# A change to a kernel

A Trainium2 kernel in raw Bass. Each change is traced through the code before it is run; then its result is given, and at the end why.

## The inputs

From the reference program:

~~~python
kernel_name = 'mk_adaln_d2_jaxref_r8_2d658a'
~~~

The reference program's inputs, by name, type and shape:

~~~text
L0_attn_x: float32 [2, 512, 256]
L0_attn_W_rvk: float32 [768, 256]
L0_attn_W_out: float32 [256, 256]
L0_attn_time_decay: float32 [256]
L0_attn_time_first: float32 [256]
L0_ffn_w_router: float32 [256, 32]
L0_ffn_corr_bias: float32 [32]
L0_ffn_gate_w: float32 [32, 256, 176]
L0_ffn_up_w: float32 [32, 256, 176]
L0_ffn_down_w: float32 [32, 176, 256]
L0_ffn_sh_gate_w: float32 [256, 352]
L0_ffn_sh_up_w: float32 [256, 352]
L0_ffn_sh_down_w: float32 [352, 256]
L0_c: float32 [2, 256]
L0_wmod: float32 [256, 1536]
L1_attn_w1: float32 [320, 256]
L1_attn_b1: float32 [320]
L1_attn_conv_w: float32 [320, 320, 4]
L1_attn_conv_b: float32 [320]
L1_attn_wa: float32 [320, 320]
L1_attn_ba: float32 [320]
L1_attn_wx: float32 [320, 320]
L1_attn_bx: float32 [320]
L1_attn_lam: float32 [320]
L1_attn_w2: float32 [256, 320]
L1_attn_b2: float32 [256]
L1_ffn_W1: float32 [1024, 256]
L1_ffn_W2: float32 [256, 1024]
L1_ffn_W3: float32 [1024, 256]
L1_c: float32 [2, 256]
L1_wmod: float32 [256, 1536]
~~~

## The kernel

This version passes the check below. Parts that the changes do not touch are left out, as marked.

~~~python
from contextlib import ExitStack
import numpy as np
import concourse.bass as bass
from concourse import mybir
F32 = mybir.dt.float32
F32R = mybir.dt.float32r
F16 = mybir.dt.float16
BF16 = mybir.dt.bfloat16
I32 = mybir.dt.int32
U32 = mybir.dt.uint32
ALU = mybir.AluOpType
ACT = mybir.ActivationFunctionType
AX = mybir.AxisListType
P = 128
B = 2
S = 512
C = 256
CT = C // P
NT = B * S // P
TB = S // P
E = 32
# ... lines 22 to 24 left out
TOPK = 6
M = 176
MH = M // 2
SHM = 2 * M
SHT = 3
SH_ROWS = [P, P, SHM - 2 * P]
# ... lines 31 to 38 left out
R_ROWS = [P, P, R - 2 * P]
# ... lines 40 to 45 left out
GATE_ORDER = ((3, 4), (0, 1, 2)), ((0, 1, 2), (3, 4))
# ... lines 47 to 51 left out
(P_TD, P_TF, P_B1, P_CB, P_BA, P_BX, P_LAM, P_C0, P_C1, P_TOK, P_J, P_ZERO) = (
    0, 2, 4, 7, 10, 13, 17, 20, 24, 28, 36, 37)
P_COLS = 40
# ... lines 55 to 70 stand in the diff
    with ExitStack() as ctx:
        def sb(name, shape, dt=F32):
            return ctx.enter_context(nc.sbuf_tensor(name, shape, dt))
        def sb_at(name, shape):
            at = -(-nc.sbuf_base // 32) * 32
            return sb(name, shape), at
        def rounded(name, at, *shape):
            return nc.alloc_sbuf_tensor_at(name, [P, *shape], F32R, offset=at)[(slice(None),) * (1 + len(shape))]
        def sem(name):
            return ctx.enter_context(nc.semaphore(name))
        bank = [ctx.enter_context(nc.psum_tensor(f"bank{i}", [P, 512], F32)) for i in range(8)]
        GUW, DNW = 4 * M, 2 * C
        DN0 = E * GUW
        arena, arena_at = sb_at("arena", [P, E * (GUW + DNW)])
        gu = arena[:, 0:DN0]
        dn = arena[0:MH, DN0:DN0 + E * DNW]
        def carve(limit, start):
            top = [start]
            def take(n, name=None):
                start = top[0]
                top[0] += n + -n % 8
                assert top[0] <= limit, (top[0], limit)
                whole = arena[:, start:start + n]
                return (whole, rounded(name, arena_at + 4 * start, n)) if name else whole
# ... lines 95 to 97 left out
        ident = con[:, K_ID:K_ID + P]
# ... lines 99 to 104 left out
        rstd = sb("rstd", [P, NT])
        mhalf = sb("mhalf", [P, NT])
# ... lines 107 to 112 stand in the diff
        shdn = sh_mem[:, CT * 2 * SHM:].rearrange("p (k n) -> p k n", k=SHT)
        router = sb("router", [P, CT, E])
        cbias = sb("cbias", [P, E])
        TW = 4 * C + 2 * C + 2 * 2 * M + 2 * C + 2 * C
        tile_mem, tile_mem_at = sb_at("tile_mem", [P, TW])
        o = 0
        xg = [tile_mem[:, o + i * C:o + (i + 1) * C] for i in range(4)]; o += 4 * C
        xgT = [tile_mem[:, o + i * C:o + (i + 1) * C] for i in range(2)]; o += 2 * C
        sil = [tile_mem[:, o + i * M:o + (i + 1) * M] for i in range(2)]; o += 2 * M
# ... lines 122 to 129 stand in the diff
        o = (SHT + 1) * S
        def temp(*shape):
# ... lines 132 to 174 left out
        EARLY = 14
        take = carve(DN0, EARLY * GUW)
        X = take(NT * C).rearrange("p (t c) -> p t c", t=NT)
        rvk = take(CT * 3 * C).rearrange("p (k n) -> p k n", k=CT)
        wout = take(CT * C).rearrange("p (k n) -> p k n", k=CT)
        sig = [take(S) for _ in range(2)]
        O = take(S + 1)
        Q = take(S + 1)
# ... lines 183 to 193 stand in the diff
        def parts(name, n, k):
            w, l = take1(n, name + "l")
            return [tiles(v, k) for v in (w, l, take1(n, name + "h")[1])]
        w1w, w1l = [tiles(v, CT) for v in take1(CT * R, "w1l")]
        o = len(CONV_K) * R
        conv_mem = take1(2 * o + (2 + RT) * SW, "conv_r")
        fhw, fhl = [tiles(v[:, 0:HT * S], HT) for v in conv_mem]
# ... lines 201 to 210 left out
        f2w, f2l = [tiles(v, HT) for v in take1(HT * C, "f2l")]
        f2t, f2h = [tiles(v, HT) for v in take1(HT * C, "f2h")]
# ... lines 213 to 219 stand in the diff
        yg_w = [m[0] if i < 2 else m for i, m in enumerate(yg_mem)]
        yg = [tiles(m, TOPK) for m in yg_w]
        rS, iS, aS, a2 = [tiles(m[:, 0:RT * S], RT) for m in yg_w]
        hsh, hsl = [tiles(m[1][:, 0:RT * S], RT) for m in yg_mem[0:2]]
        x_r = rounded("x_r", hT_at, CT, 2 * S)
        xh, xl, xw = x_r[:, :, 0:S], x_r[:, :, S:2 * S], hT[:, :, S:2 * S]
        hc = tiles(sh_mem[:, 0:RT * S], RT)
# ... lines 227 to 234 left out
        par_in, rvk_in, wout_in, route_in, sh_in = [sem(n) for n in (
            "par_in", "rvk_in", "wout_in", "route_in", "sh_in")]
        wm0_in = [sem(f"wm0_in{n}") for n in range(3)]
        x_in_s = [sem(f"x_in{b}") for b in range(B)]
        gu_early, gu_late, dn_in = sem("gu_early"), sem("gu_late"), sem("dn_in")
        quads_ready = sem("quads_ready")
        mod_out = [sem(f"mod_out{i}") for i in range(2)]
        modB_in = [sem(f"modB_in{i}") for i in range(2)]
# ... lines 243 to 247 left out
        wm1_in, w1_in, conv_in, gate_in, w2_in, f13_in, f2_in, out_out = [sem(n) for n in (
            "wm1_in", "w1_in", "conv_in", "gate_in", "w2_in", "f13_in", "f2_in", "out_out")]
        act_step, dve_step, pool_step = sem("act_step"), sem("dve_step"), sem("pool_step")
        silc_ready = sem("silc_ready")
        modps_done = sem("modps_done")
        modrow_ready = sem("modrow_ready")
        modT_done = sem("modT_done")
        modcol_ready = sem("modcol_ready")
# ... lines 256 to 258 left out
        hT_ready = sem("hT_ready")
        rvk_done = sem("rvk_done")
        exparg_ready, exp_ready = sem("exparg_ready"), sem("exp_ready")
# ... lines 262 to 267 stand in the diff
        x_done = sem("x_done")
        logit_done, score_ready = sem("logit_done"), sem("score_ready")
# ... lines 270 to 295 left out
        def counter(eng, s):
            n = [0]
            def step(ins):
                ins.then_inc(s, 1)
                n[0] += 1
                return n[0]
            def settle(k=None):
                eng.wait_ge(s, n[0] if k is None else k)
# ... lines 304 to 309 left out
        def _(sp_):
            sp_.dma_start(par[:, :], small).then_inc(par_in, 16)
            sp_.dma_start(con[:, :], consts).then_inc(par_in, 16)
            xv = x_in.rearrange("(t p) c -> p t c", p=P)
# ... lines 314 to 343 stand in the diff
            for b in range(B):
                sp_.wait_ge(x_done, b + 1)
                sp_.dma_start(x1_dram[:, b * TB * C:(b + 1) * TB * C],
                              X[:, b * TB:(b + 1) * TB, :].rearrange("p t c -> p (t c)")).then_inc(x1_out, 16)
# ... lines 348 to 361 left out
            def pick(t):
                src = y_dram.rearrange("(k t p) c -> t p k c", k=TOPK + 1, p=P)[t, :, 1:TOPK + 1, :]
                sp_.dma_start(yg[t % YG], src).then_inc(yg_in[t % YG], 16)
# ... lines 365 to 371 left out
            sp_.wait_ge(mod_out[1], 16)
# ... lines 373 to 375 left out
            for b in range(B):
                src = mod_dram[b:b + 1, GA * C:(GA + 1) * C].to_broadcast([P, C])
                sp_.dma_start(ga1[:, b, :], src).then_inc(modB_in[1], 16)
# ... lines 379 to 381 left out
            for b in range(B):
                src = mod_dram[b:b + 1, GB * C:(GB + 1) * C].to_broadcast([P, C])
                sp_.dma_start(gb1[:, b, :], src).then_inc(modB_in[1], 16)
# ... lines 385 to 389 left out
                sp_.wait_ge(x_done, 2 * B + b + 1)
                sp_.dma_start(ov[:, b * TB:(b + 1) * TB, :], X2[:, b * TB:(b + 1) * TB, :]).then_inc(out_out, 16)
# ... lines 392 to 410 stand in the diff
                    for h in range(CT):
                        j = CT * n + h
                        mm = pe.transpose(bank[at][:, B * j:B * (j + 1)], row[:, j * P:(j + 1) * P], ident[0:B, 0:B])
                mm.then_inc(modT_done, 1)
            def transposes(n, b, wait_free, banks=(0, 1)):
                pe.wait_ge(norm_ready, n + 1)
                if wait_free is not None:
                    pe.wait_ge(*wait_free)
                for c in range(CT):
                    for t in range(TB):
                        mm = pe.transpose(bank[banks[c]][:, t * P:(t + 1) * P], norm[:, b * TB + t, c * P:(c + 1) * P], ident)
                    mm.then_inc(normT_done, 1)
            def token_rows(b):
                for t in range(TB):
                    for c in range(CT):
                        mm = pe.transpose(bank[ROW_BANKS[b][t // 2]][:, (t % 2) * C + c * P:(t % 2) * C + (c + 1) * P],
                                          hT[:, c, b * S + t * P:b * S + (t + 1) * P], ident)
                mm.then_inc(h2T_done, 1)
# ... lines 429 to 432 left out
            def project(b, banks):
                for t in range(TB):
                    for k in range(CT):
                        mm = pe.matmul(bank[banks[t // 2]][:, (t % 2) * C:(t % 2 + 1) * C],
                                       hT[:, k, b * S + t * P:b * S + (t + 1) * P], wg[b][:, k, :],
                                       start=False, stop=(k == CT - 1), skip_group_check=True)
                    if t == 1:
                        mm.then_inc(half_done, 1)
# ... lines 441 to 476 stand in the diff
                project(b, RES_BANKS[b])
            pe.wait_ge(route_in, 32)
            for b in range(B):
# ... lines 480 to 482 left out
                pe.wait_ge(hT_ready, CT * (B + b + 1))
                for t in range(b * TB, (b + 1) * TB):
                    for k in range(CT):
                        mm = pe.matmul(bank[6][:, t * E:(t + 1) * E], hT[:, k, t * P:(t + 1) * P], router[:, k, :],
                                       start=(k == 0), stop=(k == CT - 1))
            mm.then_inc(logit_done, 1)
            def shared_in(b, parts):
                for m, h in (divmod(i, 2) for i in parts):
                    c0 = h * SHM + m * P
                    for k in range(CT):
                        mm = pe.matmul(bank[2 + 2 * m + h][0:SH_ROWS[m], :], shgu[:, k, c0:c0 + SH_ROWS[m]],
                                       hT[:, k, b * S:(b + 1) * S], start=(k == 0), stop=(k == CT - 1))
                    mm.then_inc(shps_done, 1)
            def shared_out(b, banks, ts):
                for t in ts:
                    for k in range(SHT):
                        mm = pe.matmul(bank[banks[t // 2]][:, (t % 2) * C:(t % 2 + 1) * C],
                                       sh_hid[0:SH_ROWS[k], k, t * P:(t + 1) * P], shdn[0:SH_ROWS[k], k, :],
                                       start=(k == 0), stop=(k == SHT - 1))
                if ts[-1] == TB - 1:
                    mm.then_inc(shy_done, 1)
# ... lines 504 to 507 left out
            pe.wait_ge(modcol_ready, 3)
# ... lines 509 to 518 left out
            mm.then_inc(rank_done, 1)
# ... lines 520 to 522 left out
            pe.transpose(bank[1][0:1, 256:256 + SLOT_TILES], ej[:, :], ident[0:SLOT_TILES, 0:SLOT_TILES]).then_inc(ejT_done, 1)
# ... lines 524 to 723 left out
        def _(act):
            step, settle = counter(act, act_step)
            act.wait_ge(par_in, 32)
            act.activation(silc[:, :], par[:, P_C0:P_C0 + 8], ACT.Silu).then_inc(silc_ready, 1)
# ... lines 728 to 730 left out
            def modulated(n, b, layer, sh, sc, banks=(0, 1)):
                if n in (0, 2, 4):
                    act.wait_ge(modcol_ready, n // 2 + 1)
                if layer == 1:
                    for dst, done in (([xh[:, c, :] for c in range(CT)], hT_ready),
                                      ([xw[:, c, :] for c in range(CT)], hT_whole)):
                        for c in range(CT):
                            if done is hT_ready:
                                act.wait_ge(normT_done, CT * n + c + 1)
                            act.activation(dst[c], bank[banks[c]][:, :], ACT.Identity,
                                           bias=modcol[:, layer, CT * sh + c, b:b + 1],
                                           scale=modcol[:, layer, CT * sc + c, b:b + 1]).then_inc(done, 1)
                    return
                for c in range(CT):
                    act.wait_ge(normT_done, CT * n + c + 1)
                    dst = hT[:, c, b * S:(b + 1) * S]
                    act.activation(dst, bank[banks[c]][:, :], ACT.Identity, bias=modcol[:, layer, CT * sh + c, b:b + 1],
                                   scale=modcol[:, layer, CT * sc + c, b:b + 1]).then_inc(hT_ready, 1)
            def exps(u):
                r, m = rz[u % 2], mz[u % 2]
                act.wait_ge(exparg_ready, 3 * u + 1)
                act.activation(t1[u % 2], t1[u % 2], ACT.Exp, bias=wneg[:, u % CT:u % CT + 1]).then_inc(exp_ready, 1)
                act.wait_ge(exparg_ready, 3 * u + 2)
                act.activation(t2[u % 2], t2[u % 2], ACT.Exp).then_inc(exp_ready, 1)
                act.wait_ge(exparg_ready, 3 * u + 3)
                over = step(act.activation(r, m, ACT.Relu))
                step(act.activation(m, m, ACT.Relu, scale=-1.0))
                settle(over)
                act.activation(r, r, ACT.Exp, scale=-1.0).then_inc(exp_ready, 1)
                settle()
                act.activation(m, m, ACT.Exp, scale=-1.0).then_inc(exp_ready, 1)
# ... lines 762 to 767 left out
            def inverses(u):
                act.wait_ge(den_ready, u + 1)
# ... lines 770 to 789 stand in the diff
            act.wait_ge(modT_done, 3)
            for sh, sc in ((SA, CA), (SB, CB)):
                w = CT * B
                dst = modcol[:, 1, :, :].rearrange("p j b -> p (j b)")
                act.activation(dst[:, w * sh:w * (sh + 1)], bank[4][:, w * sh:w * (sh + 1)], ACT.Copy)
                ins = act.activation(dst[:, w * sc:w * (sc + 1)], bank[4][:, w * sc:w * (sc + 1)], ACT.Identity, bias=1.0)
            ins.then_inc(modcol_ready, 1)
            def keep_x(b):
                act.wait_ge(norm_ready, B + b + 1)
                for h in range(2):
                    t0 = b * TB + 2 * h
                    ins = act.activation(X[:, t0:t0 + 2, :].rearrange("p t c -> p (t c)"), bank[RES_BANKS[b][h]][:, :], ACT.Copy)
                ins.then_inc(x_done, 1)
# ... lines 803 to 805 left out
            def token_rows(b):
                act.wait_ge(h2T_done, b + 1)
                for h in range(2):
                    t0 = b * TB + 2 * h
                    ins = act.activation(norm[:, t0:t0 + 2, :].rearrange("p t c -> p (t c)"), bank[ROW_BANKS[b][h]][:, :], ACT.Copy)
                ins.then_inc(h2_ready, 1)
# ... lines 812 to 826 left out
            def shared_copy(b, banks):
                act.wait_ge(shy_done, b + 1)
                if b == 0:
                    act.wait_ge(h2_out, 16 * B)
                for h in range(2):
# ... lines 832 to 837 stand in the diff
                v = onehot_j[:, t % TB * TOPK:(t % TB + 1) * TOPK, :]
                act.activation(v, v, ACT.Copy, scale=par[:, P_TOK + t:P_TOK + t + 1]).then_inc(tile_token_ready, 1)
            shared_copy(0, (2, 3))
            def copy_x(q, r):
                act.wait_ge(tx_done, 4 * q + (r + 1))
                act.activation(xgT[r % 2], bank[r % 2][:, 0:C], ACT.Copy).then_inc(xgT_ready, 1)
# ... lines 844 to 859 left out
            def weight_high(h, whole, loaded, done):
                act.wait_ge(*loaded)
                act.activation(h, whole, ACT.Copy).then_inc(done, 1)
# ... lines 863 to 878 left out
            def recur_hidden(b):
                if b:
                    act.wait_ge(conv_done, RT)
                for dst, done in ((h1h, h1_ready), (h1w, h1_whole)):
                    for m in range(RT):
# ... lines 884 to 891 left out
                        ins.then_inc(done, 1)
# ... lines 893 to 916 left out
            def decays(b):
                act.wait_ge(gates_ready, 2 * RT * (b + 1))
                act.wait_ge(sp_ready, 1)
                for dst, row, done in ((a2, 5, a2_ready), (aS, 4, a_ready)):
                    for m in range(RT):
                        n = R_ROWS[m]
                        act.activation(dst[0:n, m, :], rS[0:n, m, :], ACT.Exp, scale=sp[0:n, row, m:m + 1]).then_inc(done, 1)
            def roots(b):
                act.wait_ge(a2min_ready, 2 * (b + 1))
                for v in (a2[:, 0:2, :], a2[0:64, 2, :]):
                    act.activation(v, v, ACT.Sqrt, bias=1.0, scale=-1.0).then_inc(mult_ready, 1)
            def recur_high(b):
                for m in range(RT):
                    n = R_ROWS[m]
                    act.wait_ge(hs_ready, RT * b + m + 1)
                    act.activation(hsh[0:n, m, :], iS[0:n, m, :], ACT.Copy).then_inc(hs_high, 1)
            def ffn_high(b, h):
                n = HT * b + h
                act.wait_ge(fhid_ready, n + 1)
                act.activation(fhh[:, h, :], fhw[:, h, :], ACT.Copy).then_inc(fhid_high, 1)
# ... lines 937 to 972 left out
        def _(pool):
            step, settle = counter(pool, pool_step)
            def inverse_root(n):
                ts = slice((n % B) * TB, (n % B + 1) * TB)
                pool.wait_ge(ve_ready, n + 1)
                if n == 0:
                    pool.wait_ge(mhalf_ready, 1)
# ... lines 980 to 1009 stand in the diff
                if j >= 4:
                    pool.wait_ge(tx_done, j - 3)
# ... lines 1012 to 1042 left out
            for v in h1l + h1h:
                for cols in (slice(0, PAD), slice(PAD - 2 + S, SW)):
                    ins = pool.tensor_copy(v[:, cols], zero.to_broadcast([P, cols.stop - cols.start]))
            ins.then_inc(pads_ready, 1)
# ... lines 1047 to 1050 left out
        def _(dve):
            step, settle = counter(dve, dve_step)
            tt, ts_, stt = dve.tensor_tensor, dve.tensor_scalar, dve.scalar_tensor_tensor
# ... lines 1054 to 1067 left out
            step(ts_(didx[:, :], didx[:, :], par[:, P_J:P_J + 1], None, ALU.add))
            def mod_cols(layer, pairs, n):
                dve.wait_ge(modT_done, n + 1)
                for sh, sc in pairs:
                    w = CT * B
                    dst = modcol[:, layer, :, :].rearrange("p j b -> p (j b)")
# ... lines 1074 to 1086 stand in the diff
                return X[:, t, :]
            def x_sum(t):
# ... lines 1089 to 1092 left out
            def sum_stats(b):
                for t in range(TB):
# ... lines 1095 to 1101 stand in the diff
                    for t in tiles:
                        norm_stats(t, src)
                settle()
                for t in tiles:
# ... lines 1106 to 1117 stand in the diff
                for h in range(2):
                    step(tt(tmp[h].rearrange("p (t c) -> p t c", t=2),
                            bank[banks[h]][:, :].rearrange("p (t c) -> p t c", t=2), g, ALU.mult))
                settle()
                for h in range(2):
                    v = x[:, b * TB + 2 * h:b * TB + 2 * h + 2, :]
# ... lines 1124 to 1143 stand in the diff
                dve.wait_ge(rvk_done, RVK_COUNT[u][0])
                if u == 0:
                    dve.wait_ge(act_step, 2)
                else:
                    dve.wait_ge(exparg_ready, 3 * u)
                step(dve.tensor_tensor_scan(O[:, 1:S + 1], wneg[:, c:c + 1].to_broadcast([P, S]), k, START,
                                            ALU.add, ALU.max))
                settle()
                tt(t1[u % 2], O[:, 0:S], O[:, 1:S + 1], ALU.subtract).then_inc(exparg_ready, 1)
                tt(t2[u % 2], k, O[:, 1:S + 1], ALU.subtract).then_inc(exparg_ready, 1)
                stt(mz[u % 2], k, par[:, P_TF + c:P_TF + c + 1], O[:, 0:S], ALU.add, ALU.subtract)\
                    .then_inc(exparg_ready, 1)
            def sums(u):
# ... lines 1157 to 1169 left out
                tt(r, r, m, ALU.add).then_inc(den_ready, 1)
                tt(m, m, v, ALU.mult).then_inc(v_used, 1)
                dve.wait_ge(v_used, u + 1)
                step(tt(a2_, a2_, m, ALU.add))
            def outputs(u):
# ... lines 1175 to 1177 left out
                step(tt(r, r, inv, ALU.mult))
                settle()
                step(stt(inv, r, -2.0, inv, ALU.add, ALU.mult))
                dve.wait_ge(sig_ready, u + 1)
                step(tt(num, num, sig[u % 2], ALU.mult))
# ... lines 1183 to 1191 stand in the diff
            outputs(1)
            sums(2)
# ... lines 1194 to 1196 left out
            sum_stats(0)
            outputs(3)
# ... lines 1199 to 1206 stand in the diff
            step(tt(sfc, scores[:, :, :], cbias[:, :].unsqueeze(1).to_broadcast([P, NT, E]), ALU.add))
            settle()
# ... lines 1209 to 1246 left out
            def shared_hidden(b, ms):
                for m in ms:
# ... lines 1249 to 1252 left out
                    tt(sh_hid[0:k, m, :], sh_sil[0:k, :], bank[3 + 2 * m][0:k, :], ALU.mult).then_inc(shhid_ready, 1)
            dve.wait_ge(mod_out[1], 16)
# ... lines 1255 to 1319 left out
            def tile_hidden(q, r):
                dve.wait_ge(sil_ready, 4 * q + (r + 1))
                tt(hid[r % 2], sil[r % 2], bank[2 + r % 2][:, M:2 * M], ALU.mult).then_inc(hid_ready, 1)
# ... lines 1323 to 1351 left out
            def weight_low(l, whole, h, rounded, done):
                dve.wait_ge(*rounded)
                low_part(l, whole, h).then_inc(done, 1)
# ... lines 1355 to 1367 left out
            def decay_rates():
                dve.wait_ge(act_step, 6)
                step(tt(sp[:, 3, :], sp[:, 3, :], sp[:, 1, :], ALU.add))
                settle()
# ... lines 1372 to 1377 stand in the diff
                        acc = shared_y[:, t, :]
                        if k == 0:
                            dve.wait_ge(yg_in[t % YG], 16 * (t // YG + 1))
                        last = step(stt(acc, yg[t % YG][:, k, :], wk[:, t, k:k + 1], acc, ALU.mult, ALU.add))
                        settle(last - len(ts) + 1)
                for t in ts:
                    last = step(tt(shared_y[:, t, :], shared_y[:, t, :], gb0[:, t // TB, :], ALU.mult))
                    settle(last - len(ts) + 1)
                for t in ts:
                    settle(last - len(ts) + 1 + ts.index(t))
                    tt(X2[:, t, :], X2[:, t, :], shared_y[:, t, :], ALU.add).then_inc(comb_done, 1)
                dve.wait_ge(comb_done, ts[-1] + 1)
            def gated_input(b):
# ... lines 1391 to 1394 left out
                for rows, ms in ((P, slice(0, 2)), (64, slice(2, 3))):
                    ins = tt(iS[0:rows, ms, :], iS[0:rows, ms, :], hc[0:rows, ms, :], ALU.mult)
                ins.then_inc(ix_ready, 1)
# ... lines 1398 to 1408 left out
            def hadamard_adds():
                dve.wait_ge(had_ready, 4)
                src, dst = f2t, f2w
                for w in (1, 2, 4):
# ... lines 1413 to 1419 left out
                    else:
                        ins[1].then_inc(f2_ready, 1)
                    src, dst = dst, src
            def gate_floor1(v, loaded):
                dve.wait_ge(modB_in[1], loaded)
# ... lines 1425 to 1430 left out
            def modulated1(n, b, sh, sc):
                for dst, done in ((xh, hT_ready), (xw, hT_whole)):
                    for c in range(CT):
                        dve.wait_ge(normT_done, CT * n + c + 1)
                        ts_(dst[:, c, :], bank[c][:, :], modcol[:, 1, CT * sc + c, b:b + 1],
                            modcol[:, 1, CT * sh + c, b:b + 1], ALU.mult, ALU.add).then_inc(done, 1)
# ... lines 1437 to 1532 left out
def _cols(a, rows=P):
    n = -(-a.shape[0] // rows) * rows
    padded = np.zeros((n,) + a.shape[1:], a.dtype)
    padded[:a.shape[0]] = a
    return np.ascontiguousarray(np.moveaxis(padded.reshape((n // rows, rows) + a.shape[1:]), 0, 1))
# ... lines 1538 to 1544 left out
def _lay_out(i):
# ... lines 1546 to 1571 left out
    wa, wx = i["L1_attn_wa"].T, i["L1_attn_wx"].T
    gates = np.concatenate([wa[:, :2 * P], wx[:, :2 * P], wa[:, 2 * P:], wx[:, 2 * P:]], axis=1)
    gates = np.concatenate([gates, gates[2 * P:]], axis=0)
    w2 = np.concatenate([i["L1_attn_w2"].T, i["L1_attn_b2"][None]], axis=0)
    return {
# ... lines 1577 to 1583 stand in the diff
        "w_shgu": _cols(np.concatenate([i["L0_ffn_sh_gate_w"], i["L0_ffn_sh_up_w"]], axis=1)),
        "w_shdn": _cols(i["L0_ffn_sh_down_w"]),
        "w_1": _cols(i["L1_attn_w1"].T),
        "w_conv": conv,
        "w_gates": _cols(gates), "w_2": _cols(w2),
        "w_f13": _cols(np.concatenate([i["L1_ffn_W1"].T, i["L1_ffn_W3"].T], axis=1)),
# ... lines 1590 to 1601 left out
~~~

## The check

Each version is built for the chip and then run in the instruction-level simulator with its race detector on. The run must end, and the outputs must be finite and agree with the reference within bounds. A version can fail by a data race, a semaphore race, a deadlock, NaN or inf, wrong values, a read of memory that it has not written, or a refusal by the build. The simulator fills memory that was never written with NaN and refuses most reads of bytes that still belong to an earlier tile. The race detector takes semaphore waits and drains, with what follows from them, as order. Queue order serves between TensorE's matmuls and transposes, except in the row-tile case below; on another engine it does not order a compute instruction's write after an earlier compute instruction's read, whatever the distance. It also counts as data races, when nothing orders them, two engines on one PSUM bank and 32-partition quadrant, reads included; two matmuls from different row tiles of one tiling mode into one bank and quadrant; and two Pool instructions in which different Q7 cores both read or both write the same 16 partitions, the cores being counted from each operand's start partition. A wait on an engine's compute instruction covers its earlier compute instructions. Most reads of SBUF or PSUM bytes last written under another tensor's name are refused, padding included.

## Change 1, to the kernel above

~~~diff
--- before.py
+++ after.py
@@ -55,16 +55,17 @@
 K_ID, K_TRI, K_HAD, K_IOTA, K_THR = 0, P, 2 * P, 3 * P, 4 * P
 K_COLS = 4 * P + G
 SA, CA, GA, SB, CB, GB = range(6)
-MOD_BANKS = (2, 3, 4), (0, 1, 4)
+MOD_BANKS = 0, 1, 4
+COL_BANK = 5
 RES_BANKS = (0, 1), (2, 3)
 LN2_BANKS = (5, 7), (0, 1)
 ROW_BANKS = (5, 7), (0, 1)
-RVK_ORDER = ([(c, i) for c in range(CT) for i in range(3)], [(c, i) for i in (0, 2, 1) for c in range(CT)])
+RVK_ORDER = [[(c, i) for i in order for c in range(CT)] for order in ((0, 1, 2), (0, 2, 1))]
 RVK_COUNT = [{i: 3 * CT * b + RVK_ORDER[b].index((c, i)) + 1 for i in range(3)} for b in range(B) for c in range(CT)]
 def two_layers(nc, x_in, small, consts, wmod0, wmod1, w_rvk, w_out, w_router, corr_bias,
                w_gu, w_dn, w_shgu, w_shdn, w_1, w_conv, w_gates, w_2, w_f13, w_f2, out):
     mod_dram = nc.dram_tensor("mod_dram", (B, 6 * C), F32, kind="Internal").ap()
-    modg_dram = nc.dram_tensor("modg_dram", (B, 2 * C), F32, kind="Internal").ap()
+    modg_dram = nc.dram_tensor("modg_dram", (B, C), F32, kind="Internal").ap()
     h2_dram = nc.dram_tensor("h2_dram", (B * S, C), F32, kind="Internal").ap()
     x1_dram = nc.dram_tensor("x1_dram", (P, NT * C), F32, kind="Internal").ap()
     y_dram = nc.dram_tensor("y_dram", ((TOPK + 1) * B * S, C), F32, kind="Internal").ap()
@@ -107,6 +108,7 @@
         silc = sb("silc", [P, 8])
         modcol = sb("modcol", [P, 2, 6 * CT, B])
         wneg = sb("wneg", [P, CT])
+        gacol = sb("gacol", [P, 3, CT * B])
         gb0 = sb("gb0", [P, B, C])
         sh_mem, sh_mem_at = sb_at("sh_mem", [P, CT * 2 * SHM + SHT * C])
         shgu = sh_mem[:, 0:CT * 2 * SHM].rearrange("p (k n) -> p k n", k=CT)
@@ -122,8 +124,8 @@
         hid = [tile_mem[:, o + i * M:o + (i + 1) * M] for i in range(2)]; o += 2 * M
         hidT = [tile_mem[0:MH, o + i * 2 * P:o + (i + 1) * 2 * P] for i in range(2)]; o += 2 * C
         yt = [norm[:, TB + r, :] for r in range(4)]
-        modrow0 = tile_mem[0:B, 0:6 * C]
-        ga0 = tile_mem[:, 6 * C:6 * C + B * C].rearrange("p (b n) -> p b n", b=B)
+        modrow1 = tile_mem[0:B, 0:6 * C]
+        gb_raw, gb_sign, gb_row = [tile_mem[0:B, (6 + i) * C:(7 + i) * C] for i in range(3)]
         sh_hid = tile_mem[:, 0:SHT * S].rearrange("p (m n) -> p m n", m=SHT)
         sh_sil = tile_mem[:, SHT * S:(SHT + 1) * S]
         scores = sb("scores", [P, NT, E])
@@ -183,11 +185,9 @@
         PP = take(S + 1)
         t1, t2, rz, mz = [[take(S) for _ in range(2)] for _ in range(4)]
         Bv = take(S)
-        modg = take(2 * C)[0:B, :]
-        wg_mem = take(2 * C)
-        sign0 = wg_mem[0:B, :].rearrange("p (h n) -> p h n", h=2)
-        wg = [wg_mem.rearrange("p (k n) -> p k n", k=CT), wout]
-        wm0 = arena[:, DN0 - 6 * C * CT:DN0].rearrange("p (k n) -> p k n", k=CT)
+        wt, wg0 = [take(CT * C).rearrange("p (k n) -> p k n", k=CT) for _ in range(2)]
+        wg = [wg0, wout]
+        wm0 = arena[:, DN0:DN0 + CT * 6 * C].rearrange("p (k n) -> p k n", k=CT)
         take1 = carve(E * (GUW + DNW), 0)
         YG = 4
         tiles = lambda v, n: v.rearrange("p (i n) -> p i n", i=n)
@@ -213,7 +213,6 @@
         f13_mem = take1(2 * CT * 2 * H, "f13_r")
         f13w, f13l = [tiles(v[:, 0:CT * 2 * H], CT) for v in f13_mem]
         f13h = tiles(f13_mem[1][:, CT * 2 * H:], CT)
-        modrow1 = modrow0
         wm1 = arena[:, DN0 + DN_LATE * DNW:DN0 + DN_LATE * DNW + CT * 6 * C].rearrange("p (k n) -> p k n", k=CT)
         hch, hcl = [tiles(take1(RT * S, n)[1], RT) for n in ("hch", "hcl")]
         yg_mem = [take1(TOPK * C, n) for n in ("hsh", "hsl", None, None)]
@@ -262,6 +261,8 @@
         sig_ready, den_ready, inverse_ready, v_used = [sem(n) for n in (
             "sig_ready", "den_ready", "inverse_ready", "v_used")]
         modg_ready = sem("modg_ready")
+        gbraw_ready, garaw_ready, gacol_ready, wt_ready, wgT_done = [sem(n) for n in (
+            "gbraw_ready", "garaw_ready", "gacol_ready", "wt_ready", "wgT_done")]
         yT_ready = sem("yT_ready")
         proj_done = sem("proj_done")
         wg_ready, half_done = sem("wg_ready"), sem("half_done")
@@ -314,30 +315,29 @@
             sp_.dma_start(X[:, 0:TB, :], xv[:, 0:TB, :]).then_inc(x_in_s[0], 16)
             sp_.dma_start(wm0[:, :, 0:512], wmod0[:, :, 0:512]).then_inc(wm0_in[0], 16)
             sp_.dma_start(rvk, w_rvk).then_inc(rvk_in, 16)
+            sp_.dma_start(X[:, TB:NT, :], xv[:, TB:NT, :]).then_inc(x_in_s[1], 16)
             for n in range(1, 3):
                 sp_.dma_start(wm0[:, :, n * 512:(n + 1) * 512], wmod0[:, :, n * 512:(n + 1) * 512]).then_inc(wm0_in[n], 16)
-            sp_.dma_start(X[:, TB:NT, :], xv[:, TB:NT, :]).then_inc(x_in_s[1], 16)
             sp_.dma_start(wout, w_out).then_inc(wout_in, 16)
+            for k in range(CT):
+                sp_.dma_start(wm1[:, k, :], wmod1[:, k, :]).then_inc(wm1_in, 16)
             sp_.dma_start(router[:, :, :], w_router).then_inc(route_in, 16)
             sp_.dma_start(cbias[:, :], corr_bias).then_inc(route_in, 16)
             sp_.dma_start(shgu[:, :, :], w_shgu).then_inc(sh_in, 16)
             sp_.dma_start(shdn[:, :, :], w_shdn).then_inc(sh_in, 16)
-            sp_.wait_ge(modg_ready, 1)
-            sp_.dma_start(modg_dram, modg).then_inc(mod_out[0], 16)
-            sp_.wait_ge(mod_out[0], 16)
-            for b in range(B):
-                for dst, at in ((ga0[:, b, :], 0), (gb0[:, b, :], 1)):
-                    src = modg_dram[b:b + 1, at * C:(at + 1) * C].to_broadcast([P, C])
-                    sp_.dma_start(dst, src).then_inc(modB_in[0], 16)
-            for k in range(CT):
-                sp_.dma_start(wm1[:, k, :], wmod1[:, k, :]).then_inc(wm1_in, 16)
             guv = w_gu.rearrange("p (e n) -> p e n", e=E)
             step_e = 7
             for e in range(0, EARLY, step_e):
                 sp_.dma_start(gu[:, e * GUW:(e + step_e) * GUW], guv[:, e:e + step_e, :].rearrange("p e n -> p (e n)")).then_inc(gu_early, 16)
+            sp_.wait_ge(modg_ready, 1)
+            sp_.dma_start(modg_dram, gb_row).then_inc(mod_out[0], 16)
+            sp_.wait_ge(mod_out[0], 16)
+            for b in range(B):
+                sp_.dma_start(gb0[:, b, :], modg_dram[b:b + 1, :].to_broadcast([P, C])).then_inc(modB_in[0], 16)
+            sp_.wait_ge(modT_done, 2)
             for e in range(0, DN_LATE, 8):
                 sp_.dma_start(dn[:, e * DNW:(e + 8) * DNW], w_dn[:, e * DNW:(e + 8) * DNW]).then_inc(dn_in, 16)
-            sp_.wait_ge(modrow_ready, 6)
+            sp_.wait_ge(modrow_ready, 3)
             sp_.dma_start(mod_dram, modrow1).then_inc(mod_out[1], 16)
             sp_.dma_start(dn[:, DN_LATE * DNW:E * DNW], w_dn[:, DN_LATE * DNW:E * DNW]).then_inc(dn_in, 16)
             h2v = h2_dram.rearrange("(t p) c -> p t c", p=P)
@@ -392,19 +392,34 @@
             sp_.wait_ge(out_out, 16 * B)
         @block.tensor
         def _(pe):
-            def mod_rows(layer, ns):
-                wm = (wm0, wm1)[layer]
+            def mod_columns(chunks):
+                for n in chunks:
+                    for j in range(CT * n, CT * (n + 1)):
+                        for k in range(CT):
+                            mm = pe.matmul(bank[COL_BANK][:, B * j:B * (j + 1)], wm0[:, k, j * P:(j + 1) * P],
+                                           silc[:, B * k:B * (k + 1)], start=(k == 0), stop=(k == CT - 1))
+                mm.then_inc(modT_done, 1)
+            def gate_row(n):
+                for k in range(CT):
+                    mm = pe.matmul(bank[COL_BANK][0:B, 256:256 + C], silc[:, B * k:B * (k + 1)],
+                                   wm0[:, k, n * C:(n + 1) * C], start=(k == 0), stop=(k == CT - 1))
+            def mod_rows(ns):
+                pe.wait_ge(wm1_in, 16 * CT)
                 for n in ns:
-                    if layer == 0:
-                        pe.wait_ge(wm0_in[n], 16)
-                    elif n == 0:
-                        pe.wait_ge(wm1_in, 16 * CT)
-                    if layer and n == 2:
+                    if n < 2:
+                        pe.wait_ge(wg_ready, n + 1)
+                    else:
                         pe.wait_ge(sig_ready, CT + 1)
                     for k in range(CT):
-                        mm = pe.matmul(bank[MOD_BANKS[layer][n]][0:B, :], silc[:, 4 * layer + B * k:4 * layer + B * (k + 1)],
-                                       wm[:, k, n * 512:(n + 1) * 512], start=(k == 0), stop=(k == CT - 1))
+                        mm = pe.matmul(bank[MOD_BANKS[n]][0:B, :], silc[:, 4 + B * k:4 + B * (k + 1)],
+                                       wm1[:, k, n * 512:(n + 1) * 512], start=(k == 0), stop=(k == CT - 1))
                     mm.then_inc(modps_done, 1)
+            def gated_weights(b):
+                pe.wait_ge(wt_ready, b + 1)
+                for k in range(CT):
+                    for d in range(CT):
+                        mm = pe.transpose(bank[b][:, k * C + d * P:k * C + (d + 1) * P], wt[:, d, k * P:(k + 1) * P], ident)
+                mm.then_inc(wgT_done, 1)
             def mod_cols(chunks, row, rows, at=5):
                 pe.wait_ge(modrow_ready, rows)
                 for n in chunks:
@@ -441,36 +456,39 @@
                 mm.then_inc(proj_done, 1)
             pe.wait_ge(par_in, 32)
             pe.wait_ge(silc_ready, 1)
-            mod_rows(0, range(1))
-            mod_cols((SA, CA), modrow0, 1)
+            pe.wait_ge(wm0_in[0], 16)
+            mod_columns((SA, CA))
             for b in range(B):
                 transposes(b, b, (hT_ready, CT * b) if b else None)
                 if b == 0:
-                    mod_rows(0, range(1, 3))
+                    pe.wait_ge(rvk_in, 16)
+                else:
+                    pe.wait_ge(wm0_in[1], 16)
+                    pe.wait_ge(wm0_in[2], 16)
+                    pe.wait_ge(exparg_ready, 3 * CT)
+                    gate_row(GB)
+                    mod_columns((GA, SB, CB))
                 pe.wait_ge(hT_ready, CT * (b + 1))
-                if b == 0:
-                    pe.wait_ge(rvk_in, 16)
-                    pe.wait_ge(modrow_ready, 3)
                 for c, i in RVK_ORDER[b]:
-                    if (b, c, i) == (0, 1, 0):
-                        mod_cols((SB, CB), modrow0, 3)
-                        pe.wait_ge(modcol_ready, 2)
                     m0 = (2 - i) * C + c * P
                     if b:
                         pe.wait_ge(*((exparg_ready, 3 * c + 3), (v_used, c + 1), (sig_ready, c + 1))[i])
+                        if 2 + 3 * c + i == COL_BANK:
+                            pe.wait_ge(modcol_ready, 2)
                     for k in range(CT):
                         mm = pe.matmul(bank[2 + 3 * c + i][:, :], rvk[:, k, m0:m0 + P],
                                        hT[:, k, b * S:(b + 1) * S], start=(k == 0), stop=(k == CT - 1))
                     mm.then_inc(rvk_done, 1)
-            pe.wait_ge(hT_ready, CT * B)
-            mod_rows(1, range(3))
+            for b in range(B):
+                gated_weights(b)
+            mod_rows(range(3))
             for b in range(B):
                 if b:
-                    mod_cols((SA, CA, SB, CB), modrow1, 6, 4)
+                    mod_cols((SA, CA, SB, CB), modrow1, 3, 4)
                     pe.wait_ge(exparg_ready, 3 * CT * b + 3)
                     pe.wait_ge(v_used, CT * b + 1)
                 else:
-                    pe.wait_ge(modrow_ready, 5)
+                    pe.wait_ge(modrow_ready, 2)
                 preload_x(b, RES_BANKS[b])
                 pe.wait_ge(wg_ready, b + 1)
                 pe.wait_ge(yT_ready, CT * (b + 1))
@@ -770,20 +788,44 @@
                 step(act.activation(t1[u % 2], rz[u % 2], ACT.Ln))
                 settle()
                 act.activation(t1[u % 2], t1[u % 2], ACT.Exp, scale=-1.0).then_inc(inverse_ready, 1)
+            def late_columns():
+                act.wait_ge(modT_done, 2)
+                src = bank[COL_BANK]
+                w = CT * B
+                act.activation(gb_raw, src[0:B, 256:256 + C], ACT.Copy).then_inc(gbraw_ready, 1)
+                act.activation(gacol[:, 0, :], src[:, w * GA:w * (GA + 1)], ACT.Copy).then_inc(garaw_ready, 1)
+                dst = modcol[:, 0, :, :].rearrange("p j b -> p (j b)")
+                act.activation(dst[:, w * SB:w * (SB + 1)], src[:, w * SB:w * (SB + 1)], ACT.Copy)
+                act.activation(dst[:, w * CB:w * (CB + 1)], src[:, w * CB:w * (CB + 1)], ACT.Identity, bias=1.0)\
+                   .then_inc(modcol_ready, 1)
+            def gate_weights(b):
+                if b == 0:
+                    act.wait_ge(wout_in, 16)
+                    act.wait_ge(gacol_ready, 1)
+                for d in range(CT):
+                    ins = act.activation(wt[:, d, :], wout[:, d, :], ACT.Copy, scale=gacol[:, 2, B * d + b:B * d + b + 1])
+                ins.then_inc(wt_ready, 1)
+            def keep_weights(b):
+                act.wait_ge(wgT_done, b + 1)
+                act.activation(wg[b].rearrange("p k n -> p (k n)"), bank[b][:, :], ACT.Copy).then_inc(wg_ready, 1)
             modulated(0, 0, 0, SA, CA)
             settle()
             exps(0)
+            exps(1)
             modulated(1, 1, 0, SA, CA)
-            exps(1)
+            late_columns()
             receptances(0)
             inverses(0)
             inverses(1)
+            gate_weights(0)
             exps(2)
+            keep_weights(0)
+            gate_weights(1)
             receptances(1)
-            act.wait_ge(modg_ready, 1)
+            keep_weights(1)
             for n in range(3):
-                act.wait_ge(modps_done, 3 + n + 1)
-                act.activation(modrow1[:, n * 512:(n + 1) * 512], bank[MOD_BANKS[1][n]][0:B, :], ACT.Copy).then_inc(modrow_ready, 1)
+                act.wait_ge(modps_done, n + 1)
+                act.activation(modrow1[:, n * 512:(n + 1) * 512], bank[MOD_BANKS[n]][0:B, :], ACT.Copy).then_inc(modrow_ready, 1)
             inverses(2)
             exps(3)
             inverses(3)
@@ -832,6 +874,7 @@
                     dst = shared_y[:, b * TB + 2 * h:b * TB + 2 * h + 2, :].rearrange("p t c -> p (t c)")
                     ins = act.activation(dst, bank[banks[h]][:, :], ACT.Copy)
                 ins.then_inc(shy_ready, 1)
+            act.wait_ge(mod_out[0], 16)
             shared_silu(0, lambda: token_rows(1))
             for t in range(NT):
                 act.wait_ge(onehot_j_ready, t + 1)
@@ -980,30 +1023,18 @@
                 pool.tensor_tensor(rstd[:, ts], ve[:, ts], mhalf[:, ts], ALU.pow).then_inc(rstd_ready, 1)
             for n in range(B):
                 inverse_root(n)
-            def gate_rows():
-                rows = modrow0.rearrange("p (h c n) -> p h c n", h=2, c=3)[:, :, 2, :]
-                g = modg.rearrange("p (h n) -> p h n", h=2)
-                step(pool.tensor_scalar(sign0, rows, 0.0, 2.0, ALU.is_ge, ALU.mult))
-                settle()
-                step(pool.tensor_scalar(sign0, sign0, -1.0, None, ALU.add))
-                settle()
-                step(pool.tensor_tensor(g, rows, sign0, ALU.mult))
-                settle()
-                step(pool.tensor_scalar(g, g, 0.25, None, ALU.max))
-                settle()
-                pool.tensor_tensor(g, g, sign0, ALU.mult).then_inc(modg_ready, 1)
-            def gated_weights():
-                pool.wait_ge(wout_in, 16)
-                pool.wait_ge(modg_ready, 1)
-                pool.wait_ge(modB_in[0], 16 * 2 * B)
-                for b in range(B):
-                    if b:
-                        pool.wait_ge(wg_ready, b)
-                    pool.tensor_tensor(wg[b], wout, ga0[:, b, :].unsqueeze(1).to_broadcast([P, CT, C]), ALU.mult)\
-                        .then_inc(wg_ready, 1)
-            pool.wait_ge(modrow_ready, 3)
-            gate_rows()
-            gated_weights()
+            def gate_row():
+                step(pool.tensor_scalar(gb_sign, gb_raw, 0.0, 2.0, ALU.is_ge, ALU.mult))
+                settle()
+                step(pool.tensor_scalar(gb_sign, gb_sign, -1.0, None, ALU.add))
+                settle()
+                step(pool.tensor_tensor(gb_row, gb_raw, gb_sign, ALU.mult))
+                settle()
+                step(pool.tensor_scalar(gb_row, gb_row, 0.25, None, ALU.max))
+                settle()
+                pool.tensor_tensor(gb_row, gb_row, gb_sign, ALU.mult).then_inc(modg_ready, 1)
+            pool.wait_ge(gbraw_ready, 1)
+            gate_row()
             for n in range(B, 2 * B):
                 inverse_root(n)
             def gather(j):
@@ -1074,13 +1105,15 @@
                     dve.tensor_copy(dst[:, w * sh:w * (sh + 1)], bank[5][:, w * sh:w * (sh + 1)])
                     ins = ts_(dst[:, w * sc:w * (sc + 1)], bank[5][:, w * sc:w * (sc + 1)], 1.0, None, ALU.add)
                 ins.then_inc(modcol_ready, 1)
-            def gate_floor(g, sign, size):
+            def gate_floor(g, sign, size, done=None):
                 step(stt(size, g, -1.0, g, ALU.mult, ALU.max))
                 settle()
                 ts_(sign, g, 0.0, 2.0, ALU.is_ge, ALU.mult)
                 step(ts_(size, size, 0.25, None, ALU.max))
                 settle()
-                return step(stt(g, sign, -1.0, size, ALU.add, ALU.mult))
+                if done is None:
+                    return step(stt(g, sign, -1.0, size, ALU.add, ALU.mult))
+                stt(size, sign, -1.0, size, ALU.add, ALU.mult).then_inc(done, 1)
             def norm_stats(t, src):
                 step(dve.bn_stats(out=stats[:, t, :], in_=src(t)))
             def x0(t):
@@ -1095,7 +1128,7 @@
                     if t % 2 == 0:
                         dve.wait_ge((half_done, proj_done)[t // 2], b + 1)
                     norm_stats(b * TB + t, x_sum)
-            def layer_norm(n, src, stats_done=False):
+            def variance(n, src, stats_done=False):
                 b = n % B
                 tiles = range(b * TB, (b + 1) * TB)
                 if not stats_done:
@@ -1106,12 +1139,16 @@
                     step(dve.bn_aggr(out=mv[:, t, :], in_=stats[:, t, :]))
                 settle()
                 ts_(ve[:, b * TB:(b + 1) * TB], mv[:, b * TB:(b + 1) * TB, 1], EPS, None, ALU.add).then_inc(ve_ready, 1)
+            def normalise(n, src):
                 if n >= B:
                     dve.wait_ge(normT_done, CT * (n - B + 1))
                 dve.wait_ge(rstd_ready, n + 1)
-                for t in tiles:
+                for t in range((n % B) * TB, (n % B + 1) * TB):
                     ins = ts_(norm[:, t, :], src(t), mv[:, t, 0:1], rstd[:, t:t + 1], ALU.subtract, ALU.mult)
                 ins.then_inc(norm_ready, 1)
+            def layer_norm(n, src, stats_done=False):
+                variance(n, src, stats_done)
+                normalise(n, src)
             def residual(x, b, gate, done, free, tmp, banks=(0, 1)):
                 dve.wait_ge(proj_done, done)
                 g = gate.unsqueeze(1).to_broadcast([P, 2, C])
@@ -1124,20 +1161,6 @@
                     ins = tt(v, v, tmp[h].rearrange("p (t c) -> p t c", t=2), ALU.add)
                 ins.then_inc(x_done, 1)
                 dve.wait_ge(x_done, free)
-            def row_copies(ns):
-                for n in ns:
-                    dve.wait_ge(modps_done, n + 1)
-                    dve.tensor_copy(modrow0[:, n * 512:(n + 1) * 512], bank[2 + n][0:B, :]).then_inc(modrow_ready, 1)
-            for b in range(B):
-                dve.wait_ge(x_in_s[b], 16)
-                if b == 0:
-                    layer_norm(0, x0)
-                    row_copies(range(1))
-                    mod_cols(0, ((SA, CA),), 0)
-                else:
-                    row_copies(range(1, 3))
-                    layer_norm(1, x0)
-                    mod_cols(0, ((SB, CB),), 1)
             def exponents(u):
                 c = u % CT
                 k = bank[2 + 3 * c][:, :]
@@ -1183,9 +1206,17 @@
                 settle()
                 dve.wait_ge(rvk_done, 3 * CT * (b + 1))
                 stt(hT[:, c, b * S:(b + 1) * S], num, -1.0, inv, ALU.mult, ALU.mult).then_inc(yT_ready, 1)
+            dve.wait_ge(x_in_s[0], 16)
+            layer_norm(0, x0)
+            mod_cols(0, ((SA, CA),), 0)
+            dve.wait_ge(x_in_s[1], 16)
+            variance(1, x0)
             exponents(0)
+            normalise(1, x0)
             exponents(1)
             sums(0)
+            dve.wait_ge(garaw_ready, 1)
+            gate_floor(gacol[:, 0, :], gacol[:, 1, :], gacol[:, 2, :], gacol_ready)
             sums(1)
             outputs(0)
             exponents(2)
@@ -1199,8 +1230,8 @@
             layer_norm(2, x_sum, stats_done=True)
             sum_stats(1)
             layer_norm(3, x_sum, stats_done=True)
-            dve.wait_ge(modB_in[0], 16 * 2 * B)
             dve.wait_ge(route_in, 32)
+            dve.wait_ge(mod_out[0], 16)
             dve.memset(gsx[:, :, G:], BIG)
             dve.memset(sfx[:, :, E:], BIG)
             dve.wait_ge(score_ready, 1)
@@ -1372,6 +1403,8 @@
                 ts_(sp[:, 4, :], sp[:, 3, :], -8.0, None, ALU.mult)
                 ts_(sp[:, 5, :], sp[:, 3, :], -16.0, None, ALU.mult).then_inc(sp_ready, 1)
             def combine(*ts):
+                if ts[0] == 0:
+                    dve.wait_ge(modB_in[0], 16 * B)
                 dve.wait_ge(shy_ready, ts[-1] // TB + 1)
                 for k in range(TOPK):
                     for t in ts:
@@ -1577,7 +1610,7 @@
         "x": i["L0_attn_x"].reshape(B * S, C),
         "small": small, "consts": consts,
         "wmod0": _cols(i["L0_wmod"]), "wmod1": _cols(i["L1_wmod"]),
-        "w_rvk": _cols(i["L0_attn_W_rvk"].T), "w_out": _cols(i["L0_attn_W_out"].T),
+        "w_rvk": _cols(i["L0_attn_W_rvk"].T), "w_out": _cols(i["L0_attn_W_out"]),
         "w_router": _cols(i["L0_ffn_w_router"]),
         "corr_bias": np.ascontiguousarray(np.broadcast_to(i["L0_ffn_corr_bias"], (P, E))),
         "w_gu": gu, "w_dn": dn,
~~~

### Trace

1. The hunks, in order.
   - Constants: `MOD_BANKS = 0, 1, 4`, `COL_BANK = 5`, a new `RVK_ORDER[0]`, and `modg_dram` narrowed to (B, C).
   - SBUF: `gacol` [P,3,4] is new. `gb_raw/gb_sign/gb_row` lie in `tile_mem`, `wt`/`wg0` in the arena, and `wm0` moves to DN0.
   - Semaphores: `gbraw_ready, garaw_ready, gacol_ready, wt_ready, wgT_done`.
   - SP: `X` half 1 and `wm1` load earlier, only the gb row is broadcast, and dn loads wait on `modT_done` 2.
   - PE: `mod_columns`, `gate_row`, `gated_weights`; new waits before banks 5, 0, 1, 4.
   - ACT: `late_columns`, `gate_weights`, `keep_weights`; `exps(1)` moves ahead.
   - Pool: the gb row only. DVE: `layer_norm` is split, `gate_floor` writes `size`, the waits change. Host: `w_out` is not transposed.

2. Arena space. `take` starts at 14*704 = 9856. X 2048, rvk 1536, wout 512, sig 1024, O/Q/PP 3*520, t1..mz 4096, Bv 512, wt and wg0 1024 sum to 12312, ending at 22168, below DN0 = 22528. `wm0` takes DN0..DN0+3072, dn experts 0 to 5. dn loads there follow `sp_.wait_ge(modT_done, 2)`, the increment after the last `wm0` matmul. `wm1` starts at expert DN_LATE; that definition is left out. The loop in steps of 8 with 6 experts' room gives at least 8 and at most 24, so it does not touch `wm0`. `gacol` adds 48 B per partition; the full total cannot be formed.

3. Bank 5, first pass. `mod_columns((SA, CA))` writes columns 0..3 (j=0,1) and 16..19 (j=8,9). Could the `start` of one j destroy another? It clears bits, not data, as the Trainium skill's PSUM page states, and each j runs k=0 then k=1 with nothing between. DVE `mod_cols` reads them after `modT_done` 1 and gives `modcol_ready` 1. ACT `modulated(0)` waits for it and PE waits `hT_ready` 2 before rvk writes bank 5. Ordered.

4. Bank 5, second pass. rvk (c=1,i=0) put k there for b=0. PE waits `exparg_ready` 6, so the scan and both readers of `exponents(1)` are finished. `gate_row(GB)` writes [0:2, 256:512]; `mod_columns((GA,SB,CB))` writes columns 8..19. Quadrant 0 bits are cleared, but the row group is already complete. `wm0_in[1]` and `[2]` cover columns 512..1535. ACT reads after `modT_done` 2; PE waits `modcol_ready` 2, attached to ACT's last read, before (1,0) of b=1. The increments of `modcol_ready` come from DVE, then ACT; ACT has already waited for 1, so no other increment can meet the wait for 2.

5. Does the new order cycle? PE transposes b=1 need `norm_ready` 2, so `normalise(1)`, after `exponents(0)`, which needs `rvk_done` 1. RVK_COUNT is now {1,3,5} and {2,4,6}. All six b=0 products are issued without waiting on DVE. `exponents(1)` needs `rvk_done` 2. ACT `exps(1)` needs `exparg_ready` 6 and comes before `modulated(1)`, which needs the transposes; neither side needs `modulated(1)`. `late_columns` needs PE after exparg 6. DVE then does `sums(0)`, waits `garaw_ready` from `late_columns`, and `sums(1)`. PE's b=1 products need `sig_ready` 1, 2 from `receptances(0)` and `v_used` 1, 2 from the sums. No cycle so far.

6. The weight chain: `gate_weights(0)` follows `inverses(1)` (den_ready 2 from `sums(1)`) and waits `gacol_ready` and `wout_in`. PE `gated_weights(0)` follows twelve rvk products. `exps(2)` needs `exponents(2)`, which needs rvk_done 7 and `outputs(0)`, hence `inverses(0)`. Then `keep_weights(0)`, `gate_weights(1)`, `receptances(1)`, `keep_weights(1)`. PE waits `wt_ready` 2 before the second transposes, and mod_rows n=0,1 wait `wg_ready` 1, 2. `receptances` is left out; its buffers are freed by outputs that do not depend on `keep_weights(1)`. It ends.

7. Memory of that chain. `wt` is rewritten by ACT after `wgT_done` 1, so PE has read it. `wg[1]` is `wout`: does `keep_weights(1)` overwrite it after ACT's own reads with an order? It waits `wgT_done` 2, PE waited `wt_ready` 2, and that increment completes ACT's reads. Banks 0 and 1 were last read by `modulated(1)`; PE waited `hT_ready` 4. Bank 4 is freed by `sig_ready` 3; preload into 0,1 waits `modrow_ready` 2, and `mod_cols` into bank 4 waits 3. Each reader is covered.

8. Values. `wout[p,d,:]` is now W_out row d*128+p, an output channel. The scale is `gacol[:,2,B*d+b]`, which `gate_floor` computes from `gacol[:,0,:]`, copied from columns 8..11 = B*(CT*GA+d)+b. The transpose puts [input, output] at k*C+d*P, which is `wg[b][:,k,:]`. `gate_floor` gives |g|, floors it at 0.25, and multiplies by sign-1 where sign is 0 or 2, with settles between; correct. The unstepped sign op is covered by the later stepped one on the same engine. Pool computes the same formula for gb.

9. `tile_mem` aliases. gb_raw is 1536..1791, gb_sign 1792..2047, gb_row 2048..2303. `sh_sil` covers the first two, the temps from 2048 cover the third. ACT waits `mod_out[0]` 16 before `shared_silu`; DVE waits it before the `gsx`/`sfx` memsets. `mod_out[0]` follows `modg_ready`, which follows Pool's last read of gb_sign. Which temps are touched elsewhere and earlier is left out (lines 1054 to 1067 and 132 to 174); the printed lines show none.
   modrow1 (0..1535) is sent after `modrow_ready` 3, and `mod_out[1]` still gates the hidden tile. The removed `act.wait_ge(modg_ready, 1)` protected a row that no longer exists.

10. gb0: two DMAs give `modB_in[0]` 32 = 16*B, waited in `combine` when `ts[0] == 0`. The old waits for 16*2*B are both deleted. The gb row reaches DRAM before `mod_out[0]` 16, then is read back. `modT_done` totals 3 (two `mod_columns`, one `mod_cols`), matching ACT's wait for 3; `modps_done` 1..3 and `modrow_ready` 3 match too.

11. Steps in `act_step`: the new functions add none, and `exps`/`inverses` keep their mutual order, so the fixed waits for 2 and 6 keep their meaning. `variance(1)` settles before `ve`, and `normalise(1)` waits `rstd_ready` 2 from Pool, issued before Pool's new wait on `gbraw_ready`.

12. No fault was found. The riskiest new access is the reuse of bank 5 for columns and gate row between two k products, closed by `pe.wait_ge(exparg_ready, 3 * CT)` and `pe.wait_ge(modcol_ready, 2)`. The unprinted temps over gb_row leave some doubt. The forecast is a pass.

Verdict before the run: it passes the check (chance of passing: 82 in 100).

### Result

The version passed the check. It also gave the right result on a Trainium2 chip.

## Why change 1 passed

A near version failed with a data race:

~~~text
RaceCondition: Single-core race (core 0)
WRITE(tile_mem) without proper synchronization with prior op READ(tile_mem) that updates mod_out0 to 16, but this WRITE only waited on mod_out0 >= 0. The prior op is SDMA packets on HWDGE queue of SP (qSPDynamicHW) engines 0,1 (#17 on engine 0).
Prior Instruction I-87 :  SP DMACopy wait:S[modg_ready]>=1 out=[dt.float32@modg_dram_set:[[256, 2], [1, 256]]] in=[dt.float32@tile_mem_set+2048:[[3264, 2], [1, 256]]] queue=qSPDynamicHW mode=Copy oob_is_err=True cce_op=AluOpType.bypass single_packet=False ant_dge_precooked=True  update:S[mod_out0]+=16
[cut]
~~~

From that version to this one:

~~~diff
--- before.py
+++ after.py
@@ -875,4 +875,5 @@
                     ins = act.activation(dst, bank[banks[h]][:, :], ACT.Copy)
                 ins.then_inc(shy_ready, 1)
+            act.wait_ge(mod_out[0], 16)
             shared_silu(0, lambda: token_rows(1))
             for t in range(NT):
@@ -1231,4 +1232,5 @@
             layer_norm(3, x_sum, stats_done=True)
             dve.wait_ge(route_in, 32)
+            dve.wait_ge(mod_out[0], 16)
             dve.memset(gsx[:, :, G:], BIG)
             dve.memset(sfx[:, :, E:], BIG)
~~~

The most fragile place is `gb_row`, the third slice `tile_mem[0:B, (6 + i) * C:(7 + i) * C]`, columns 2048 to 2303. The SP DMA `sp_.dma_start(modg_dram, gb_row).then_inc(mod_out[0], 16)` reads it, and the scratch that `temp` hands out likely starts at the same column, `o = (SHT + 1) * S` = 2048; the body of `temp` is left out.

The near version's message names that DMA, I-87, as the READ at `tile_mem_set+2048`. It says the later WRITE waited only on `mod_out0 >= 0`. The writer is cut off; likely it is a DVE scratch write such as the one to `sfc`. This version puts `dve.wait_ge(mod_out[0], 16)` before it.

The other added line, `act.wait_ge(mod_out[0], 16)`, stands before `shared_silu(0, ...)`. `sh_sil` is columns 1536 to 2047, over `gb_raw` and `gb_sign`, not over `gb_row`. It orders ACT after Pool's reads, because the DMA waits `modg_ready`, which Pool's last instruction raises. What that line alone prevents is not run.

The deciding rule, from the check's text, is that the detector takes semaphore waits and what follows from them as order. The Trainium skill's DMA page agrees that only the full 16 means that all data has landed. Bank 5's reuse is closed by the waits on `exparg_ready` 6 and `modcol_ready` 2.

The trace in hindsight. The forecast was right. Step 9 decided it: it found both overlays and both `mod_out[0]` waits, though step 12 ranked bank 5 as the riskier place.

Step 3 is false in "16..19 (j=8,9)": `SA, CA, GA, SB, CB, GB = range(6)` makes CA = 1, so j = 2, 3 and the columns are 4..7. The ordering found there does not depend on it. Step 1 is wrong to count bank 4 among the new waits: `pe.wait_ge(sig_ready, CT + 1)` stood before that bank in the old `mod_rows` too, and only the `modrow_ready` count before `mod_cols` changed, from 6 to 3.

Step 2's bound of 24 for the dn loads and its claim that `wm1` misses `wm0` rest on the left-out DN_LATE. Steps 5 and 6 lean on the left-out `receptances`, and step 9 on left-out temps. The pass settles these doubts for the simulator, and the chip run gave the right result.

To carry over. When a small row is placed in scratch that other engines later reuse, list every engine whose later writes cover its columns, and find on each a wait that follows the row's last reader, a DMA's full completion count included.
